# Per-slot completion semaphores for transposes and softmax-reciprocal transfers, with wait counts computed per round of the unrolled loop

A Trainium2 kernel in raw Bass, reviewed for correctness before it was run.

## The reference

~~~python
import numpy as np
import jax
import jax.numpy as jnp
def _softmax(x, axis=-1):
    return jax.nn.softmax(x, axis=axis)
def _gelu(x):
    return jax.nn.gelu(x, approximate=True)
def _silu(x):
    return jax.nn.silu(x)
def _sigmoid(x):
    return jax.nn.sigmoid(x)
def _layernorm(x, axis=-1, eps=1e-05):
    m = jnp.mean(x, axis=axis, keepdims=True)
    v = jnp.var(x, axis=axis, keepdims=True)
    return (x - m) / jnp.sqrt(v + eps)
def _scatter_add(tgt, idx, src, axis=0):
    return tgt.at[idx].add(src)
def _segment_sum(src, seg, n):
    return jax.ops.segment_sum(src, seg, n)
kernel_name = 'mk_conv_seq_d2_conv_nchw512_r4_034d18'
def setup_inputs(seed: int=0):
    np.random.seed(seed)
    _w = jnp.asarray
    def _rec_inputs():
        import jax
        import jax.numpy as jnp
        _gk = jax.random.key(seed)
        x = -0.0003929 + 0.9999 * jax.random.normal(jax.random.fold_in(_gk, 1), (32, 128, 32, 32), jnp.float32)
        return x
    x = _rec_inputs()
    def _L0_conv_setup():
        import jax, jax.numpy as jnp
        import numpy as np
        N, C, H, W = (32, 128, 32, 32)
        D = C // 2
        def _conv1x1(x, Wt, bt):
            return jnp.einsum('nchw,oc->nohw', x, Wt) + bt[None, :, None, None]
        key = jax.random.key(seed)
        ks = jax.random.split(key, 7)
        s = 0.05
        return {'x': jax.random.normal(ks[0], (N, C, H, W), jnp.float32), 'W_theta': jax.random.normal(ks[1], (D, C), jnp.float32) * s, 'b_theta': jax.random.normal(ks[2], (D,), jnp.float32) * s, 'W_phi': jax.random.normal(ks[3], (D, C), jnp.float32) * s, 'b_phi': jax.random.normal(ks[4], (D,), jnp.float32) * s, 'W_fuse': jax.random.normal(ks[5], (C, C), jnp.float32) * s, 'b_fuse': jax.random.normal(ks[6], (C,), jnp.float32) * s}
    _L0_conv_all = _L0_conv_setup()
    _L0_conv_in = {k: v for k, v in _L0_conv_all.items() if k in ('W_theta', 'b_theta', 'W_phi', 'b_phi', 'W_fuse', 'b_fuse')}
    del _L0_conv_all
    def _L1_conv_setup():
        import jax, jax.numpy as jnp
        import numpy as np
        NUM_GROUPS = 32
        EPS = 1e-05
        def group_norm(x, w, b):
            B, C, H, W = x.shape
            xg = x.reshape(B, NUM_GROUPS, C // NUM_GROUPS, H, W)
            mean = jnp.mean(xg, axis=(2, 3, 4), keepdims=True)
            var = jnp.var(xg, axis=(2, 3, 4), keepdims=True)
            xg = (xg - mean) * jax.lax.rsqrt(var + EPS)
            xn = xg.reshape(B, C, H, W)
            return xn * w[None, :, None, None] + b[None, :, None, None]
        def conv1x1(x, w, b):
            return jnp.einsum('bchw,oc->bohw', x, w) + b[None, :, None, None]
        key = jax.random.key(seed)
        ks = jax.random.split(key, 10)
        C = 128
        x = jax.random.normal(ks[0], (4, C, 16, 16), dtype=jnp.float32)
        s = 1.0 / np.sqrt(C)
        return {'x': x, 'gn_w': jnp.ones((C,), jnp.float32), 'gn_b': jnp.zeros((C,), jnp.float32), 'q_w': jax.random.normal(ks[1], (C, C), jnp.float32) * s, 'q_b': jax.random.normal(ks[2], (C,), jnp.float32) * 0.01, 'k_w': jax.random.normal(ks[3], (C, C), jnp.float32) * s, 'k_b': jax.random.normal(ks[4], (C,), jnp.float32) * 0.01, 'v_w': jax.random.normal(ks[5], (C, C), jnp.float32) * s, 'v_b': jax.random.normal(ks[6], (C,), jnp.float32) * 0.01, 'p_w': jax.random.normal(ks[7], (C, C), jnp.float32) * s, 'p_b': jax.random.normal(ks[8], (C,), jnp.float32) * 0.01}
    _L1_conv_all = _L1_conv_setup()
    _L1_conv_in = {k: v for k, v in _L1_conv_all.items() if k in ('gn_w', 'gn_b', 'q_w', 'q_b', 'k_w', 'k_b', 'v_w', 'v_b', 'p_w', 'p_b')}
    del _L1_conv_all
    return {'x': x, 'L0_conv_W_theta': _L0_conv_in['W_theta'], 'L0_conv_b_theta': _L0_conv_in['b_theta'], 'L0_conv_W_phi': _L0_conv_in['W_phi'], 'L0_conv_b_phi': _L0_conv_in['b_phi'], 'L0_conv_W_fuse': _L0_conv_in['W_fuse'], 'L0_conv_b_fuse': _L0_conv_in['b_fuse'], 'L1_conv_gn_w': _L1_conv_in['gn_w'], 'L1_conv_gn_b': _L1_conv_in['gn_b'], 'L1_conv_q_w': _L1_conv_in['q_w'], 'L1_conv_q_b': _L1_conv_in['q_b'], 'L1_conv_k_w': _L1_conv_in['k_w'], 'L1_conv_k_b': _L1_conv_in['k_b'], 'L1_conv_v_w': _L1_conv_in['v_w'], 'L1_conv_v_b': _L1_conv_in['v_b'], 'L1_conv_p_w': _L1_conv_in['p_w'], 'L1_conv_p_b': _L1_conv_in['p_b']}
def reference(x, L0_conv_W_theta, L0_conv_b_theta, L0_conv_W_phi, L0_conv_b_phi, L0_conv_W_fuse, L0_conv_b_fuse, L1_conv_gn_w, L1_conv_gn_b, L1_conv_q_w, L1_conv_q_b, L1_conv_k_w, L1_conv_k_b, L1_conv_v_w, L1_conv_v_b, L1_conv_p_w, L1_conv_p_b):
    import jax
    import jax.numpy as jnp
    def _L0_conv_ref(x, W_theta, b_theta, W_phi, b_phi, W_fuse, b_fuse):
        import jax, jax.numpy as jnp
        import numpy as np
        N, C, H, W = (32, 128, 32, 32)
        D = C // 2
        def _conv1x1(x, Wt, bt):
            return jnp.einsum('nchw,oc->nohw', x, Wt) + bt[None, :, None, None]
        n, c, h, w = x.shape
        theta = _conv1x1(x, W_theta, b_theta)
        phi = _conv1x1(x, W_phi, b_phi)
        d = theta.shape[1]
        hw = h * w
        t = theta.reshape(n, d, hw)
        p = phi.reshape(n, d, hw)
        g = x.reshape(n, c, hw)
        scale = 1.0 / np.sqrt(float(d))
        f = jnp.einsum('ndq,ndk->nqk', t, p) * scale
        f = jax.nn.softmax(f, axis=-1)
        attn = jnp.einsum('nqk,nck->ncq', f, g).reshape(n, c, h, w)
        return x + _conv1x1(attn, W_fuse, b_fuse)
    def _L1_conv_ref(x, gn_w, gn_b, q_w, q_b, k_w, k_b, v_w, v_b, p_w, p_b):
        import jax, jax.numpy as jnp
        import numpy as np
        NUM_GROUPS = 32
        EPS = 1e-05
        def group_norm(x, w, b):
            B, C, H, W = x.shape
            xg = x.reshape(B, NUM_GROUPS, C // NUM_GROUPS, H, W)
            mean = jnp.mean(xg, axis=(2, 3, 4), keepdims=True)
            var = jnp.var(xg, axis=(2, 3, 4), keepdims=True)
            xg = (xg - mean) * jax.lax.rsqrt(var + EPS)
            xn = xg.reshape(B, C, H, W)
            return xn * w[None, :, None, None] + b[None, :, None, None]
        def conv1x1(x, w, b):
            return jnp.einsum('bchw,oc->bohw', x, w) + b[None, :, None, None]
        h_ = group_norm(x, gn_w, gn_b)
        q = conv1x1(h_, q_w, q_b)
        k = conv1x1(h_, k_w, k_b)
        v = conv1x1(h_, v_w, v_b)
        b, c, h, w = q.shape
        n = h * w
        q = q.reshape(b, c, n).transpose(0, 2, 1)
        k = k.reshape(b, c, n)
        scores = jnp.einsum('bic,bcj->bij', q, k) * c ** (-0.5)
        attn = jax.nn.softmax(scores, axis=-1)
        v = v.reshape(b, c, n)
        h_out = jnp.einsum('bcj,bij->bci', v, attn).reshape(b, c, h, w)
        return x + conv1x1(h_out, p_w, p_b)
    def _gn(v, G=32, eps=1e-05):
        B_, C_, H_, W_ = v.shape
        g = v.reshape(B_, G, C_ // G, H_, W_)
        m = jnp.mean(g, axis=(2, 3, 4), keepdims=True)
        s = jnp.var(g, axis=(2, 3, 4), keepdims=True)
        return ((g - m) / jnp.sqrt(s + eps)).reshape(v.shape)
    def _ln_c(v, eps=1e-06):
        m = jnp.mean(v, axis=1, keepdims=True)
        s = jnp.var(v, axis=1, keepdims=True)
        return (v - m) / jnp.sqrt(s + eps)
    def _ln_t(v, eps=1e-05):
        m = jnp.mean(v, axis=-1, keepdims=True)
        s = jnp.var(v, axis=-1, keepdims=True)
        return (v - m) / jnp.sqrt(s + eps)
    def _to_tokens(v):
        B_, C_, H_, W_ = v.shape
        return v.reshape(B_, C_, H_ * W_).transpose(0, 2, 1)
    def _from_tokens(t, like):
        B_, C_, H_, W_ = like.shape
        return t.transpose(0, 2, 1).reshape(B_, C_, H_, W_)
    x = _L0_conv_ref(x, L0_conv_W_theta, L0_conv_b_theta, L0_conv_W_phi, L0_conv_b_phi, L0_conv_W_fuse, L0_conv_b_fuse)
    x = _L1_conv_ref(x, L1_conv_gn_w, L1_conv_gn_b, L1_conv_q_w, L1_conv_q_b, L1_conv_k_w, L1_conv_k_b, L1_conv_v_w, L1_conv_v_b, L1_conv_p_w, L1_conv_p_b)
    return x
_drawn_inputs = setup_inputs
def setup_inputs(seed=0):
    import zlib
    import numpy as np
    out = dict(_drawn_inputs(seed))
    spreads = {'L1_conv_gn_w': (1.0, 0.2), 'L1_conv_gn_b': (0.0, 0.1)}
    factors = {'L0_conv_W_theta': 3.288,
     'L0_conv_b_theta': 8.0,
     'L0_conv_W_phi': 3.277,
     'L0_conv_b_phi': 64.0,
     'L1_conv_q_b': 44.133,
     'L1_conv_k_b': 64.0,
     'L1_conv_v_b': 5.284,
     'L1_conv_p_b': 5.476}
    for name, (base, spread) in spreads.items():
        noise = np.random.default_rng([zlib.crc32(name.encode()), seed]).standard_normal(out[name].shape)
        drawn = base * np.exp(spread * noise) if base else spread * noise
        out[name] = jnp.asarray(drawn.astype(out[name].dtype))
    for name, factor in factors.items():
        out[name] = (out[name] * factor).astype(out[name].dtype)
    return out
~~~

## The kernel before

This version failed with a semaphore race:

~~~text
SemaphoreRace: Pool (I-7023) waits for semaphore $119 pair_transposed >= 16, which can be met by SP (I-72) (incremented it to 16) and also by SP (I-76) (incremented it to 32): on hardware the wait may pass after either.
~~~

~~~python
from contextlib import ExitStack
from collections import namedtuple
import concourse.bass as bass
from concourse import mybir
F32 = mybir.dt.float32
F32R = mybir.dt.float32r
F16 = mybir.dt.float16
ALU = mybir.AluOpType
ACT = mybir.ActivationFunctionType
AX = mybir.AxisListType
C = 128
D = 64
P = 128
HALF = 512
EPS = 1e-5
GROUPS = 32
SLOTS = 16
PHASE = 8
GROUP = 4
RING = 3
CAST_LAG = 4
PV_LAG = 8
OUT_LAG = 12
E_SCALE = 32768.0
UNITS = {0: "v0", 1: "gn1", 2: "gn2", 3: "v1", 5: "k0", 6: "k1", 7: "q0", 8: "w0", 9: "q1", 10: "w1",
         11: "tp0", 13: "tp1"}
X_SLOT = 4
X_LO_SLOTS = (7, 9)
XS_SLOT = 1
XR_SLOT = 6
H_SLOT = 3
H_LO_SLOTS = (4, 5)
PHI_SLOTS = {12: "tp0", 14: "tp1"}
INS = ["x", "w_theta_t", "w_phi_t", "w_fuse_t", "q_w_t", "k_w_t", "p_w_t", "v_w", "vectors", "group_avg"]
B_TP, B_FUSE, B_Q, B_K, B_V, B_P, GN_W, GN_B = range(8)
It = namedtuple("It", "i like")
def attention_pair(nc: bass.Bass, x, w_theta_t, w_phi_t, w_fuse_t, q_w_t, k_w_t, p_w_t, v_w, vectors,
                   group_avg_in, y):
    NB, _, N = x.shape
    KB = N // P
    assert N == PHASE * P == 2 * HALF and NB >= 8
    def tile_at(g):
        i, s = divmod(g, SLOTS)
        return int(0 <= i < NB) if s < PHASE else int(1 <= i <= NB)
    def group_at(g):
        return int(g % GROUP == GROUP - 1 and tile_at(g))
    def unit_at(g):
        i, s = divmod(g, SLOTS)
        name = UNITS.get(s)
        if name in ("tp0", "tp1"):
            return int(-1 <= i <= NB - 2)
        if name in ("v0", "v1"):
            return int(0 <= i < NB)
        return int(name is not None and 1 <= i <= NB)
    def kind_at(kinds):
        return lambda g: int(UNITS.get(g % SLOTS, "-")[0] in kinds and unit_at(g))
    tp_at, direct_at, values_at = kind_at("t"), kind_at("tqk"), kind_at("vw")
    def gn1_at(g):
        return int(UNITS.get(g % SLOTS) == "gn1" and unit_at(g))
    def h_at(g):
        i, s = divmod(g, SLOTS)
        return int(s == H_SLOT and 1 <= i <= NB)
    def x_at(g):
        i, s = divmod(g, SLOTS)
        return int(s == X_SLOT and -1 <= i <= NB - 2)
    def out0_at(g):
        return int(group_at(g - OUT_LAG + 3) and (g - OUT_LAG) % SLOTS < PHASE)
    def out1_at(g):
        return int(group_at(g - OUT_LAG + 3) and (g - OUT_LAG) % SLOTS >= PHASE)
    def count(what, i, s):
        return sum(what(g) for g in range(-SLOTS, SLOTS * i + s))
    def before(what, it, s):
        if isinstance(it.i, int):
            return count(what, it.i, s)
        here_, next_ = count(what, it.like, s), count(what, it.like + 1, s)
        per = next_ - here_
        off = here_ - it.like * per
        return it.i * per + off if off >= 0 else it.i * per - (-off)
    def here(what, it, s):
        return bool(what(SLOTS * it.like + s))
    def ring(it, s):
        return count(tile_at, it.like, s) % RING
    def or_none(value):
        return max(value, 0) if isinstance(value, int) else value
    LOOPED = (NB - 3 - 2) // RING * RING
    def iterations(eng, body, first):
        for i in range(first, 2):
            body(It(i, i))
        with eng.Fori(0, LOOPED // RING) as j:
            for n in range(RING):
                body(It(j * RING + (2 + n), 2 + n))
        for i in range(2 + LOOPED, NB + 2):
            body(It(i, i))
    with ExitStack() as ctx:
        def sb(name, shape, dt=F32):
            return ctx.enter_context(nc.sbuf_tensor(name, shape, dt))
        def ps(name, shape):
            return ctx.enter_context(nc.psum_tensor(name, shape, F32))
        def sem(name):
            return ctx.enter_context(nc.semaphore(name))
        group_avg = sb("group_avg_sb", [P, P])
        vec = sb("vec", [C, 8])
        vec_ready = sb("vec_ready", [C, 3])
        neg_half = sb("neg_half", [C, 1])
        w_tp = sb("w_tp", [C, C])
        w_f = sb("w_f", [C, C])
        w_q = sb("w_q", [C, C])
        w_k = sb("w_k", [C, C])
        p_t = sb("p_t", [C, C])
        v_n = sb("v_n", [C, C])
        w_pv = sb("w_pv", [C, C])
        w_hl = {n: sb(f"w_{n}_hl", [C, 2, C], F32R) for n in ("tp", "f", "q", "k", "pv")}
        xs = sb("xs", [C, N])
        xr = sb("xr", [C, N])
        x1 = sb("x1", [C, N])
        x1_res = sb("x1_res", [C, N])
        y_sb = sb("y_sb", [C, N])
        x_hi, x_lo = sb("x_hi", [C, N], F32R), sb("x_lo", [C, N], F32R)
        h = sb("h", [C, N])
        h_hi, h_lo = sb("h_hi", [C, N], F32R), sb("h_lo", [C, N], F32R)
        theta2 = sb("theta2", [C, N], F32R)
        phi2 = sb("phi2", [C, 2, N], F32R)
        q_hi, q_lo = sb("q_hi", [C, N], F32R), sb("q_lo", [C, N], F32R)
        k_hi, k_lo = sb("k_hi", [C, N], F32R), sb("k_lo", [C, N], F32R)
        v_hi = [sb(f"v_hi{n}", [P, KB, C], F32R) for n in range(2)]
        v_lo = [sb(f"v_lo{n}", [P, KB, C], F32R) for n in range(2)]
        pair = sb("pair", [P, RING, 2, N], F16)
        pair_t = sb("pair_t", [P, RING, 2 * KB, P], F16)
        et = [sb(f"et{n}", [P, 2, KB, HALF], F32R) for n in range(2)]
        neg_max, den, rden = sb("neg_max", [P, 4]), sb("den", [P, 2, GROUP]), sb("rden", [P, 2, GROUP])
        rden_row = sb("rden_row", [P, 2, HALF])
        rden_dram = nc.dram_tensor("rden_dram", (2, P, GROUP), F32).ap()
        stats, mean_var, gmv = sb("stats", [C, 2, 6]), sb("mean_var", [C, 2]), sb("gmv", [C, 2])
        dev, dev2, gvar, gvar_eps, rstd = (sb(n, [C, 1]) for n in ("dev", "dev2", "gvar", "gvar_eps", "rstd"))
        gn_a, gn_t, gn_b = (sb(n, [C, 1]) for n in ("gn_a", "gn_t", "gn_b"))
        s_ps = ps("s_ps", [P, RING, N])
        o_ps = ps("o_ps", [C, HALF])
        m_ps = ps("m_ps", [C, HALF])
        s_wload0 = sem("layer0_weights_loaded")
        s_wload = sem("other_weights_loaded")
        s_const = sem("constants_set")
        s_scaled = sem("weights_scaled")
        s_wpv = sem("w_pv_product")
        s_wpv_sb = sem("w_pv_copied")
        s_whi = sem("weights_hi")
        s_weights = sem("weights_split")
        s_xs = sem("xs_loaded")
        s_xr = sem("xr_loaded")
        s_copy = [sem(f"x1_res_copied{n}") for n in range(2)]
        s_store = [sem(f"y_stored{n}") for n in range(2)]
        s_scores = sem("scores_ready")
        s_max = sem("neg_max_ready")
        s_exp = sem("exp_ready")
        s_pair_hi = sem("pair_hi_ready")
        s_pair = sem("pair_ready")
        s_pair_t = sem("pair_transposed")
        s_et = sem("et_ready")
        s_rden = sem("rden_ready")
        s_rden_dram = sem("rden_in_dram")
        s_rden_row = sem("rden_row_loaded")
        s_pv = sem("value_product_ready")
        s_taken = sem("value_product_taken")
        s_out = sem("output_ready")
        s_unit = sem("unit_ready")
        s_evac = sem("unit_taken_by_act")
        s_theta = sem("theta_hi_ready")
        s_direct = sem("unit_hi_lo_ready")
        s_phi = sem("phi_twice")
        s_values = sem("values_hi_lo_ready")
        s_xhi = sem("x_hi_ready")
        s_xsplit = sem("x_split")
        s_stats = sem("bn_stats_ready")
        s_mv = sem("mean_var_ready")
        s_dev, s_dev2 = sem("dev_ready"), sem("dev2_ready")
        s_veps, s_rstd, s_gna, s_gnt = (sem(n) for n in ("veps_ready", "rstd_ready", "gn_a_ready", "gn_t_ready"))
        s_gn = sem("gn_affine_ready")
        s_hhi = sem("h_hi_ready")
        s_h32 = sem("h_ready")
        s_carrier = sem("wait_carrier")
        s_h = sem("h_split")
        block = ctx.enter_context(nc.Block())
        LOADS0 = ((w_tp[:, 0:D], w_theta_t), (w_tp[:, D:C], w_phi_t), (vec[:, :], vectors), (w_f[:, :], w_fuse_t))
        LOADS = ((p_t[:, :], p_w_t), (v_n[:, :], v_w), (w_q[:, :], q_w_t),
                 (w_k[:, :], k_w_t), (group_avg[:, :], group_avg_in))
        SPLITS = (("tp", w_tp), ("f", w_f), ("q", w_q), ("k", w_k), ("pv", w_pv))
        @block.sync
        def _(sp):
            sp.dma_start(xs[:, :], x[0]).then_inc(s_xs, 16)
            for dst, src in LOADS0:
                sp.dma_start(dst, src).then_inc(s_wload0, 16)
            for dst, src in LOADS:
                sp.dma_start(dst, src).then_inc(s_wload, 16)
            def batch(t, b):
                return t[b] if isinstance(b, int) else t[bass.ds(b, 1)].rearrange("a c n -> c (a n)")
            def transposes(it, s):
                t = s - 2
                if not here(tile_at, it, t):
                    return
                n, r = before(tile_at, it, t), ring(it, t)
                sp.wait_ge(s_pair, n + 1)
                sp.wait_ge(s_et, or_none(n + 1 - RING))
                sp.sem_inc(s_carrier)
                sp.dma_start_transpose(pair_t[:, r, :, :],
                                       pair[:, r, :, :].rearrange("q a n -> q (a n)")).then_inc(s_pair_t, 16)
            def reciprocals_out(it, s):
                first = s - 5
                if not (first % GROUP == 0 and here(tile_at, it, first)):
                    return
                n, g = before(group_at, it, first), first // GROUP % 2
                sp.wait_ge(s_rden, n + 1)
                sp.wait_ge(s_rden_row, or_none(16 * n - 16))
                sp.dma_start(rden_dram[g], rden[:, g, :]).then_inc(s_rden_dram, 16)
            def reciprocals_in(it, s):
                first = s - 6
                if not (first % GROUP == 0 and here(tile_at, it, first)):
                    return
                n, g = before(group_at, it, first), first // GROUP % 2
                sp.wait_ge(s_rden_dram, 16 * n + 16)
                sp.wait_ge(s_taken, or_none(n - 1))
                sp.dma_start(rden_row[:, g, :],
                             rden_dram[g].rearrange("q t -> (q t)").partition_broadcast(P)).then_inc(s_rden_row, 16)
            def image_loads(it, s):
                i = it.i
                if s == XS_SLOT and here(x_at, it, X_SLOT) and it.like != -1:
                    sp.wait_ge(s_xsplit, 2 * before(x_at, it, 0))
                    sp.sem_inc(s_carrier)
                    sp.dma_start(xs[:, :], batch(x, i + 1)).then_inc(s_xs, 16)
                if s == XR_SLOT and here(out0_at, it, OUT_LAG):
                    sp.wait_ge(s_out, before(group_at, it, -PHASE))
                    sp.sem_inc(s_carrier)
                    sp.dma_start(xr[:, :], batch(x, i)).then_inc(s_xr, 16)
            def stores(it, s):
                if s not in (OUT_LAG - PHASE, OUT_LAG - PHASE + GROUP):
                    return
                half = (s - OUT_LAG + PHASE) // GROUP
                cols = slice(half * HALF, (half + 1) * HALF)
                if here(out1_at, it, s):
                    sp.wait_ge(s_out, before(group_at, it, s + 1 - OUT_LAG + 3))
                    sp.sem_inc(s_carrier)
                    sp.dma_start(batch(y, it.i - 2)[:, cols], y_sb[:, cols]).then_inc(s_store[half], 16)
                if here(h_at, it, H_SLOT):
                    sp.wait_ge(s_out, before(group_at, it, s + 1 - OUT_LAG + 3))
                    sp.dma_start(x1_res[:, cols], x1[:, cols]).then_inc(s_copy[half], 16)
            def phi_copies(it, s):
                unit = next((u for u, name in UNITS.items() if name == PHI_SLOTS.get(s)), None)
                if unit is None or not here(tp_at, it, unit):
                    return
                half = int(UNITS[unit][-1])
                cols = slice(half * HALF, (half + 1) * HALF)
                sp.wait_ge(s_direct, before(direct_at, it, unit) + 1)
                sp.dma_start(phi2[0:D, :, cols].bitcast(F32), phi2[D:C, :, cols].bitcast(F32)).then_inc(s_phi, 16)
            def body(it):
                for s in range(SLOTS):
                    transposes(it, s)
                    reciprocals_out(it, s)
                    reciprocals_in(it, s)
                    image_loads(it, s)
                    stores(it, s)
                    phi_copies(it, s)
            iterations(sp, body, first=-1)
            for half in range(2):
                sp.wait_ge(s_store[half], 16 * NB)
        @block.tensor
        def _(pe):
            pe.wait_ge(s_weights, 2)
            def product(out, terms, start=True, stop=True):
                for n, (lhs_t, rhs) in enumerate(terms):
                    mm = pe.matmul(out, lhs_t, rhs, start=start and n == 0, stop=stop and n == len(terms) - 1)
                return mm
            def scores(it, s, half):
                if not here(tile_at, it, s):
                    return
                if half == 0:
                    pe.wait_ge(s_pair, or_none(before(tile_at, it, s) + 1 - RING))
                    if s == 0:
                        pe.wait_ge(s_phi, 16 * before(tp_at, it, 0))
                    if s == PHASE:
                        pe.wait_ge(s_direct, before(direct_at, it, PHASE))
                    if s == PHASE + GROUP:
                        pe.wait_ge(s_direct, before(direct_at, it, 10))
                out = s_ps[:, ring(it, s), half * HALF:(half + 1) * HALF]
                t = s % PHASE
                qs, ks = slice(t * P, (t + 1) * P), slice(half * HALF, (half + 1) * HALF)
                if s < PHASE:
                    mm = product(out, [(theta2[:, qs], phi2[:, 0, ks]), (theta2[:, qs], phi2[:, 1, ks])])
                else:
                    mm = product(out, [(q_hi[:, qs], k_hi[:, ks]), (q_hi[:, qs], k_lo[:, ks]),
                                       (q_lo[:, qs], k_hi[:, ks])])
                if half == 1:
                    mm.then_inc(s_scores, 1)
            def values(it, s):
                quarter = (s - PV_LAG) % GROUP
                first = s - PV_LAG - quarter
                if not here(tile_at, it, first):
                    return
                layer = int(first % SLOTS >= PHASE)
                if quarter == 0:
                    pe.wait_ge(s_et, before(tile_at, it, first + GROUP))
                    if first % PHASE == 0:
                        pe.wait_ge(s_values, before(values_at, it, 4 if first == 0 else first + PHASE - 1))
                    pe.wait_ge(s_taken, before(group_at, it, first))
                g = first // GROUP % 2
                for kb in (2 * quarter, 2 * quarter + 1):
                    mm = product(o_ps[:, :], [(v_hi[layer][:, kb, :], et[g][:, 0, kb, :]),
                                              (v_lo[layer][:, kb, :], et[g][:, 0, kb, :]),
                                              (v_hi[layer][:, kb, :], et[g][:, 1, kb, :])],
                                 start=kb == 0, stop=kb == KB - 1)
                if quarter == 3:
                    mm.then_inc(s_pv, 1)
            def unit(it, s):
                if not here(unit_at, it, s):
                    return
                name = UNITS[s]
                pe.wait_ge(s_evac, before(unit_at, it, s))
                pe.wait_ge(s_direct, before(direct_at, it, s))
                pe.wait_ge(s_values, before(values_at, it, s))
                if name == "gn1":
                    pe.wait_ge(s_mv, before(gn1_at, it, s) + 1)
                    mm = pe.matmul(m_ps[:, 0:2], group_avg[:, :], mean_var[:, :], start=True, stop=True)
                elif name == "gn2":
                    pe.wait_ge(s_dev2, before(gn1_at, it, s))
                    mm = pe.matmul(m_ps[:, 0:1], group_avg[:, :], dev2[:, :], start=True, stop=True)
                else:
                    half = int(name[-1])
                    if name[0] in "tv":
                        images = before(x_at, it, s if name[0] == "t" else 0)
                        pe.wait_ge(s_xsplit, 2 * images - 1 + half)
                        hi, lo, w = x_hi, x_lo, w_hl["tp" if name[0] == "t" else "f"]
                    else:
                        pe.wait_ge(s_h, 2 * before(h_at, it, s) - 1 + half)
                        hi, lo, w = h_hi, h_lo, w_hl[{"k": "k", "q": "q", "w": "pv"}[name[0]]]
                    if name[0] in "vw":
                        for b in range(GROUP):
                            px = slice((GROUP * half + b) * P, (GROUP * half + b + 1) * P)
                            mm = product(m_ps[:, b * C:(b + 1) * C], [(hi[:, px], w[:, 0, :]), (lo[:, px], w[:, 0, :]),
                                                                      (hi[:, px], w[:, 1, :])])
                    else:
                        px = slice(half * HALF, (half + 1) * HALF)
                        mm = product(m_ps[:, :], [(w[:, 0, :], hi[:, px]), (w[:, 0, :], lo[:, px]),
                                                  (w[:, 1, :], hi[:, px])])
                mm.then_inc(s_unit, 1)
            def body(it):
                for s in range(SLOTS):
                    scores(it, s, 0)
                    scores(it, s, 1)
                    unit(it, s)
                    values(it, s)
            body(It(-1, -1))
            pe.wait_ge(s_wload, 16 * len(LOADS))
            pe.matmul(o_ps[:, 0:C], v_n[:, :], p_t[:, :], start=True, stop=True)
            pe.matmul(o_ps[:, C:C + 1], p_t[:, :], vec[:, B_V:B_V + 1], start=True, stop=True).then_inc(s_wpv, 1)
            body(It(0, 0))
            pe.wait_ge(s_weights, len(SPLITS))
            iterations(pe, body, first=1)
        @block.scalar
        def _(act):
            act.wait_ge(s_wload0, 16 * len(LOADS0))
            nc.scalar.activation(w_tp[:, 0:D], w_tp[:, 0:D], ACT.Copy, scale=D ** -0.5).then_inc(s_scaled, 1)
            nc.scalar.activation(vec_ready[0:D, 0:1], vec[0:D, B_TP:B_TP + 1], ACT.Copy,
                                 scale=D ** -0.5).then_inc(s_scaled, 1)
            nc.scalar.activation(vec_ready[D:C, 0:1], vec[D:C, B_TP:B_TP + 1], ACT.Copy).then_inc(s_scaled, 1)
            nc.scalar.activation(w_f[:, :], w_f[:, :], ACT.Copy, scale=1 / E_SCALE).then_inc(s_scaled, 1)
            act.wait_ge(s_scaled, 4)
            def take_unit(it, s):
                if not here(unit_at, it, s):
                    return
                name = UNITS[s]
                act.wait_ge(s_unit, before(unit_at, it, s) + 1)
                if name == "gn1":
                    nc.scalar.activation(gmv[:, :], m_ps[:, 0:2], ACT.Copy).then_inc(s_evac, 1)
                    return
                if name == "gn2":
                    nc.scalar.activation(gvar[:, :], m_ps[:, 0:1], ACT.Identity,
                                         bias=gmv[:, 1:2]).then_inc(s_evac, 1)
                    return
                half = int(name[-1])
                cols = slice(half * HALF, (half + 1) * HALF)
                if name[0] == "t":
                    act.wait_ge(s_scores, before(tile_at, it, PHASE))
                    nc.scalar.activation(theta2[0:D, cols], m_ps[0:D, :], ACT.Identity,
                                         bias=vec_ready[0:D, 0:1]).then_inc(s_theta, 1)
                    nc.scalar.activation(phi2[D:C, 0, cols], m_ps[D:C, :], ACT.Identity,
                                         bias=vec_ready[D:C, 0:1]).then_inc(s_evac, 1)
                elif name[0] in "vw":
                    act.wait_ge(s_pv, or_none(before(group_at, it, 0 if name[0] == "w" else -PHASE)))
                    nc.scalar.activation(v_hi[int(name[0] == "w")][:, GROUP * half:GROUP * (half + 1), :],
                                         m_ps[:, :].rearrange("p (b c) -> p b c", b=GROUP),
                                         ACT.Copy).then_inc(s_evac, 1)
                else:
                    act.wait_ge(s_scores, before(tile_at, it, 0))
                    hi, bias = (q_hi, vec_ready[:, 1:2]) if name[0] == "q" else (k_hi, vec[:, B_K:B_K + 1])
                    nc.scalar.activation(hi[:, cols], m_ps[:, :], ACT.Identity, bias=bias).then_inc(s_evac, 1)
            def inputs_hi(it, s):
                if here(h_at, it, s):
                    act.wait_ge(s_gn, before(h_at, it, s) + 1)
                    act.wait_ge(s_unit, before(unit_at, it, 0))
                    nc.scalar.activation(h_hi[:, :], x1[:, :], ACT.Identity, scale=gn_a[:, 0:1],
                                         bias=gn_b[:, 0:1]).then_inc(s_hhi, 1)
                if here(x_at, it, s):
                    act.wait_ge(s_xs, 16 * (before(x_at, it, s) + 1))
                    act.wait_ge(s_unit, before(unit_at, it, X_SLOT))
                    nc.scalar.activation(x_hi[:, :], xs[:, :], ACT.Copy).then_inc(s_xhi, 1)
            def exponentials(it, s):
                t = s - 1
                if not here(tile_at, it, t):
                    return
                n, r, g = before(tile_at, it, t), ring(it, t), t // GROUP % 2
                act.wait_ge(s_max, n + 1)
                if t % GROUP == 0:
                    act.wait_ge(s_rden, or_none(before(group_at, it, t) - 1))
                nc.scalar.activation(s_ps[:, r, :], s_ps[:, r, :], ACT.Exp, bias=neg_max[:, t % 4:t % 4 + 1],
                                     accum_out=den[:, g, t % GROUP:t % GROUP + 1]).then_inc(s_exp, 1)
            def pair_hi(it, s):
                t = s - 1
                if not here(tile_at, it, t):
                    return
                n, r = before(tile_at, it, t), ring(it, t)
                act.wait_ge(s_exp, n + 1)
                act.wait_ge(s_pair_t, or_none(16 * n + 16 - 16 * RING))
                nc.scalar.activation(pair[:, r, 0, :], s_ps[:, r, :], ACT.Copy, scale=E_SCALE).then_inc(s_pair_hi, 1)
            def body(it):
                for s in range(SLOTS):
                    exponentials(it, s)
                    pair_hi(it, s)
                    take_unit(it, s)
                    inputs_hi(it, s)
            body(It(-1, -1))
            act.wait_ge(s_wload, 16 * len(LOADS))
            nc.scalar.activation(w_q[:, :], w_q[:, :], ACT.Copy, scale=C ** -0.5).then_inc(s_scaled, 1)
            nc.scalar.activation(vec_ready[:, 1:2], vec[:, B_Q:B_Q + 1], ACT.Copy,
                                 scale=C ** -0.5).then_inc(s_scaled, 1)
            act.wait_ge(s_wpv, 1)
            nc.scalar.activation(w_pv[:, :], o_ps[:, 0:C], ACT.Copy, scale=1 / E_SCALE).then_inc(s_wpv_sb, 1)
            nc.scalar.activation(vec_ready[:, 2:3], o_ps[:, C:C + 1], ACT.Identity,
                                 bias=vec[:, B_P:B_P + 1]).then_inc(s_scaled, 1)
            act.wait_ge(s_scaled, 7)
            iterations(act, body, first=0)
        @block.vector
        def _(dve):
            def split_weights(n):
                name, w = SPLITS[n]
                nc.vector.tensor_copy(w_hl[name][:, 0, :], w[:, :]).then_inc(s_whi, 1)
                dve.wait_ge(s_whi, n + 1)
                nc.vector.tensor_tensor(w_hl[name][:, 1, :], w[:, :], w_hl[name][:, 0, :].bitcast(F32),
                                        ALU.subtract).then_inc(s_weights, 1)
            dve.wait_ge(s_scaled, 1)
            split_weights(0)
            dve.wait_ge(s_scaled, 4)
            split_weights(1)
            def maxima(it, s):
                t = s - 1
                if not here(tile_at, it, t):
                    return
                dve.wait_ge(s_scores, before(tile_at, it, t) + 1)
                nc.vector.tensor_reduce(neg_max[:, t % 4:t % 4 + 1], s_ps[:, ring(it, t), :], AX.X, ALU.max,
                                        negate=True).then_inc(s_max, 1)
            def pair_lo(it, s):
                t = s - 2
                if not here(tile_at, it, t):
                    return
                r = ring(it, t)
                dve.wait_ge(s_pair_hi, before(tile_at, it, t) + 1)
                nc.vector.scalar_tensor_tensor(out=pair[:, r, 1, :], in0=s_ps[:, r, :], scalar=E_SCALE,
                                               in1=pair[:, r, 0, :], op0=ALU.mult,
                                               op1=ALU.subtract).then_inc(s_pair, 1)
            def reciprocals(it, s):
                first = s - 5
                if not (first % GROUP == 0 and here(tile_at, it, first)):
                    return
                n, g = before(group_at, it, first), first // GROUP % 2
                dve.wait_ge(s_exp, before(tile_at, it, first + GROUP))
                dve.wait_ge(s_rden_dram, or_none(16 * n - 16))
                nc.vector.reciprocal(rden[:, g, :], den[:, g, :]).then_inc(s_rden, 1)
            def normalised(it, s):
                first = s - OUT_LAG
                half, g = first // GROUP % 2, first // GROUP % 2
                cols = slice(half * HALF, (half + 1) * HALF)
                if not (here(out0_at, it, s) or here(out1_at, it, s)):
                    return
                n = before(group_at, it, first)
                dve.wait_ge(s_pv, n + 1)
                dve.wait_ge(s_rden_row, 16 * n + 16)
                if here(out0_at, it, s):
                    dve.wait_ge(s_h32, before(h_at, it, s))
                    dve.wait_ge(s_hhi, before(h_at, it, s))
                    dve.wait_ge(s_copy[half], 16 * before(h_at, it, s))
                else:
                    m = before(lambda g: out1_at(g) and (g - OUT_LAG) // GROUP % 2 == half, it, s)
                    dve.wait_ge(s_store[half], 16 * m)
                to = x1 if here(out0_at, it, s) else y_sb
                nc.vector.tensor_tensor(to[:, cols].rearrange("c (t q) -> c t q", t=GROUP),
                                        o_ps[:, :].rearrange("c (t q) -> c t q", t=GROUP),
                                        rden_row[:, g, :].rearrange("c (q t) -> c t q", t=GROUP),
                                        ALU.mult).then_inc(s_taken, 1)
            def outputs(it, s):
                first = s - OUT_LAG
                half = first // GROUP % 2
                cols = slice(half * HALF, (half + 1) * HALF)
                if here(out0_at, it, s):
                    dve.wait_ge(s_taken, before(group_at, it, first) + 1)
                    dve.wait_ge(s_xr, 16 * (before(lambda g: out0_at(g) and (g - OUT_LAG) // GROUP % 2 == half, it, s) + 1))
                    nc.vector.scalar_tensor_tensor(out=x1[:, cols], in0=x1[:, cols], scalar=vec[:, B_FUSE:B_FUSE + 1],
                                                   in1=xr[:, cols], op0=ALU.add, op1=ALU.add).then_inc(s_out, 1)
                if here(out1_at, it, s):
                    dve.wait_ge(s_taken, before(group_at, it, first) + 1)
                    m = before(lambda g: out1_at(g) and (g - OUT_LAG) // GROUP % 2 == half, it, s)
                    dve.wait_ge(s_copy[half], 16 * (m + 1))
                    nc.vector.scalar_tensor_tensor(out=y_sb[:, cols], in0=y_sb[:, cols], scalar=vec_ready[:, 2:3],
                                                   in1=x1_res[:, cols], op0=ALU.add, op1=ALU.add).then_inc(s_out, 1)
            def statistics(it, s):
                if not here(out0_at, it, s):
                    return
                half = (s - OUT_LAG) // GROUP % 2
                n = before(out0_at, it, s)
                dve.wait_ge(s_out, before(group_at, it, s - OUT_LAG) + 1)
                nc.vector.bn_stats(stats[:, half, :], x1[:, half * HALF:(half + 1) * HALF]).then_inc(s_stats, 1)
                if half == 1:
                    dve.wait_ge(s_stats, n + 1)
                    dve.sem_inc(s_carrier)
                    nc.vector.bn_aggr(mean_var[:, :], stats[:, :, :].rearrange("p a b -> p (a b)")).then_inc(s_mv, 1)
            def unit_lo(it, s):
                s = s - 1
                if here(values_at, it, s):
                    name = UNITS[s % SLOTS]
                    half, layer = int(name[-1]), int(name[0] == "w")
                    part = slice(GROUP * half, GROUP * (half + 1))
                    dve.wait_ge(s_evac, before(unit_at, it, s) + 1)
                    nc.vector.tensor_tensor(v_lo[layer][:, part, :], m_ps[:, :].rearrange("p (b c) -> p b c", b=GROUP),
                                            v_hi[layer][:, part, :].bitcast(F32), ALU.subtract).then_inc(s_values, 1)
                if not here(direct_at, it, s):
                    return
                name = UNITS[s % SLOTS]
                cols = slice(int(name[-1]) * HALF, (int(name[-1]) + 1) * HALF)
                if name[0] == "t":
                    dve.wait_ge(s_theta, before(tp_at, it, s) + 1)
                    nc.vector.scalar_tensor_tensor(out=theta2[D:C, cols], in0=m_ps[0:D, :],
                                                   scalar=vec_ready[0:D, 0:1], in1=theta2[0:D, cols].bitcast(F32),
                                                   op0=ALU.add, op1=ALU.subtract)
                    hi, lo, bias, rows = phi2[D:C, 0, cols], phi2[D:C, 1, cols], vec_ready[D:C, 0:1], slice(D, C)
                elif name[0] == "q":
                    hi, lo, bias, rows = q_hi[:, cols], q_lo[:, cols], vec_ready[:, 1:2], slice(0, C)
                else:
                    hi, lo, bias, rows = k_hi[:, cols], k_lo[:, cols], vec[:, B_K:B_K + 1], slice(0, C)
                dve.wait_ge(s_evac, before(unit_at, it, s) + 1)
                nc.vector.scalar_tensor_tensor(out=lo, in0=m_ps[rows, :], scalar=bias, in1=hi.bitcast(F32),
                                               op0=ALU.add, op1=ALU.subtract).then_inc(s_direct, 1)
            def body(it):
                for s in range(SLOTS):
                    maxima(it, s)
                    pair_lo(it, s)
                    normalised(it, s)
                    unit_lo(it, s)
                    reciprocals(it, s)
                    outputs(it, s)
                    statistics(it, s)
            body(It(-1, -1))
            dve.wait_ge(s_scaled, 5)
            split_weights(2)
            dve.wait_ge(s_wload, 16 * len(LOADS))
            split_weights(3)
            dve.wait_ge(s_wpv_sb, 1)
            split_weights(4)
            dve.wait_ge(s_scaled, 7)
            iterations(dve, body, first=0)
        @block.gpsimd
        def _(pool):
            nc.gpsimd.memset(neg_half[:, :], -0.5).then_inc(s_const, 1)
            pool.wait_ge(s_const, 1)
            pool.wait_ge(s_wload0, 16 * len(LOADS0))
            def scaled(*args):
                pool.sem_inc(s_carrier)
                return nc.gpsimd.tensor_scalar(*args)
            def casts(it, s):
                t = s - CAST_LAG
                if not here(tile_at, it, t):
                    return
                n, r, g = before(tile_at, it, t), ring(it, t), t // GROUP % 2
                cols = slice(t % GROUP * P, (t % GROUP + 1) * P)
                pool.wait_ge(s_pair_t, 16 * n + 16)
                if t % GROUP == 0:
                    pool.wait_ge(s_pv, or_none(before(group_at, it, t) - 1))
                scaled(et[g][:, :, :, cols].rearrange("k a b q -> k (a b) q"), pair_t[:, r, :, :], 1.0, 1.0,
                       ALU.mult, ALU.mult).then_inc(s_et, 1)
            def rest(out, in_, hi, sem):
                nc.gpsimd.tensor_tensor(out, in_, hi.bitcast(F32), ALU.subtract).then_inc(sem, 1)
            def group_norm(it, s):
                if UNITS.get(s) == "gn1" and here(unit_at, it, s):
                    n = before(h_at, it, 0)
                    pool.wait_ge(s_evac, before(unit_at, it, s) + 1)
                    nc.gpsimd.tensor_tensor(dev[:, :], mean_var[:, 0:1], gmv[:, 0:1], ALU.subtract).then_inc(s_dev, 1)
                    pool.wait_ge(s_dev, n + 1)
                    nc.gpsimd.tensor_tensor(dev2[:, :], dev[:, :], dev[:, :], ALU.mult).then_inc(s_dev2, 1)
                if UNITS.get(s) == "gn2" and here(unit_at, it, s):
                    n = before(h_at, it, 0)
                    pool.wait_ge(s_evac, before(unit_at, it, s) + 1)
                    scaled(gvar_eps[:, :], gvar[:, :], EPS, 1.0, ALU.add, ALU.mult).then_inc(s_veps, 1)
                    pool.wait_ge(s_veps, n + 1)
                    nc.gpsimd.tensor_tensor(rstd[:, :], gvar_eps[:, :], neg_half[:, :], ALU.pow).then_inc(s_rstd, 1)
                    pool.wait_ge(s_rstd, n + 1)
                    nc.gpsimd.tensor_tensor(gn_a[:, :], rstd[:, :], vec[:, GN_W:GN_W + 1], ALU.mult).then_inc(s_gna, 1)
                    pool.wait_ge(s_gna, n + 1)
                    nc.gpsimd.tensor_tensor(gn_t[:, :], gmv[:, 0:1], gn_a[:, :], ALU.mult).then_inc(s_gnt, 1)
                    pool.wait_ge(s_gnt, n + 1)
                    nc.gpsimd.tensor_tensor(gn_b[:, :], vec[:, GN_B:GN_B + 1], gn_t[:, :],
                                            ALU.subtract).then_inc(s_gn, 1)
            def inputs_lo(it, s):
                if here(h_at, it, s):
                    n = before(h_at, it, s)
                    pool.wait_ge(s_gn, n + 1)
                    scaled(h[:, :], x1[:, :], gn_a[:, 0:1], gn_b[:, 0:1], ALU.mult,
                           ALU.add).then_inc(s_h32, 1)
                if s in H_LO_SLOTS and here(h_at, it, H_SLOT):
                    half = H_LO_SLOTS.index(s)
                    cols = slice(half * HALF, (half + 1) * HALF)
                    pool.wait_ge(s_h32, before(h_at, it, s))
                    pool.wait_ge(s_hhi, before(h_at, it, s))
                    rest(h_lo[:, cols], h[:, cols], h_hi[:, cols], s_h)
                if s in X_LO_SLOTS and here(x_at, it, X_SLOT):
                    half = X_LO_SLOTS.index(s)
                    cols = slice(half * HALF, (half + 1) * HALF)
                    pool.wait_ge(s_xhi, before(x_at, it, s))
                    rest(x_lo[:, cols], xs[:, cols], x_hi[:, cols], s_xsplit)
            def body(it):
                for s in range(SLOTS):
                    casts(it, s)
                    inputs_lo(it, s)
                    group_norm(it, s)
            iterations(pool, body, first=-1)
def kernel(x, L0_conv_W_theta, L0_conv_b_theta, L0_conv_W_phi, L0_conv_b_phi, L0_conv_W_fuse, L0_conv_b_fuse,
           L1_conv_gn_w, L1_conv_gn_b, L1_conv_q_w, L1_conv_q_b, L1_conv_k_w, L1_conv_k_b, L1_conv_v_w,
           L1_conv_v_b, L1_conv_p_w, L1_conv_p_b):
    import numpy as np
    import concourse.bacc as bacc
    from concourse.bass_utils import run_bass_kernel_spmd
    x = np.asarray(x)
    nb, c, hh, ww = x.shape
    per_group = c // GROUPS
    t = lambda w: np.ascontiguousarray(np.asarray(w).T)
    arrays = {
        "x": np.ascontiguousarray(x.reshape(nb, c, hh * ww)),
        "w_theta_t": t(L0_conv_W_theta), "w_phi_t": t(L0_conv_W_phi), "w_fuse_t": t(L0_conv_W_fuse),
        "q_w_t": t(L1_conv_q_w), "k_w_t": t(L1_conv_k_w), "p_w_t": t(L1_conv_p_w),
        "v_w": np.ascontiguousarray(L1_conv_v_w),
        "vectors": np.ascontiguousarray(np.stack(
            [np.concatenate([np.asarray(L0_conv_b_theta), np.asarray(L0_conv_b_phi)])]
            + [np.asarray(v) for v in (L0_conv_b_fuse, L1_conv_q_b, L1_conv_k_b, L1_conv_v_b, L1_conv_p_b,
                                       L1_conv_gn_w, L1_conv_gn_b)], axis=1)),
        "group_avg": np.kron(np.eye(GROUPS), np.full((per_group, per_group), 1 / per_group)).astype(np.float32),
    }
    nc = bacc.Bacc("TRN2", target_bir_lowering=False, num_devices=1)
    args = [nc.dram_tensor(f"in_{n}", arrays[n].shape, F32, kind="ExternalInput").ap() for n in INS]
    out = nc.dram_tensor("out_y", (nb, c, hh * ww), F32, kind="ExternalOutput").ap()
    attention_pair(nc, *args, out)
    r = run_bass_kernel_spmd(nc, [{f"in_{n}": arrays[n] for n in INS}], core_ids=[0])
    return np.asarray(r.results[0]["out_y"]).reshape(nb, c, hh, ww)
~~~

## The change

The kernel streams 32 images through two attention layers with hand-placed semaphores, software-pipelined over 16 slots per iteration. This version gives each ring slot of the transposed softmax pair its own DMA semaphore, and each parity of the reciprocal buffers its own pair. A wait then counts only transfers on that slot. Ring-slot counts repeat every three iterations, so `before` now derives looped wait values from the round number `j`. Each SP wait also gets its own `sem_inc(s_carrier)` instruction ahead of the DMA.

~~~diff
--- before.py
+++ after.py
@@ -32,9 +32,9 @@
 H_LO_SLOTS = (4, 5)
 PHI_SLOTS = {12: "tp0", 14: "tp1"}
 INS = ["x", "w_theta_t", "w_phi_t", "w_fuse_t", "q_w_t", "k_w_t", "p_w_t", "v_w", "vectors", "group_avg"]
 B_TP, B_FUSE, B_Q, B_K, B_V, B_P, GN_W, GN_B = range(8)
-It = namedtuple("It", "i like")
+It = namedtuple("It", "i like round")
 def attention_pair(nc: bass.Bass, x, w_theta_t, w_phi_t, w_fuse_t, q_w_t, k_w_t, p_w_t, v_w, vectors,
                    group_avg_in, y):
     NB, _, N = x.shape
     KB = N // P
@@ -69,29 +69,33 @@
         return int(group_at(g - OUT_LAG + 3) and (g - OUT_LAG) % SLOTS >= PHASE)
     def count(what, i, s):
         return sum(what(g) for g in range(-SLOTS, SLOTS * i + s))
     def before(what, it, s):
+        at = count(what, it.like, s)
         if isinstance(it.i, int):
-            return count(what, it.i, s)
-        here_, next_ = count(what, it.like, s), count(what, it.like + 1, s)
-        per = next_ - here_
-        off = here_ - it.like * per
-        return it.i * per + off if off >= 0 else it.i * per - (-off)
+            return at
+        return it.round * (count(what, it.like + RING, s) - at) + at
     def here(what, it, s):
         return bool(what(SLOTS * it.like + s))
+    ORDER = {g: count(tile_at, 0, g) for g in range(-SLOTS, SLOTS * (NB + 2))}
     def ring(it, s):
-        return count(tile_at, it.like, s) % RING
+        return ORDER[SLOTS * it.like + s] % RING
+    def same_ring(it, s):
+        r = ring(it, s)
+        return lambda g: int(tile_at(g) and ORDER[g] % RING == r)
+    def same_group(s):
+        return lambda g: int(group_at(g) and g // GROUP % 2 == s // GROUP % 2)
     def or_none(value):
         return max(value, 0) if isinstance(value, int) else value
     LOOPED = (NB - 3 - 2) // RING * RING
     def iterations(eng, body, first):
         for i in range(first, 2):
-            body(It(i, i))
+            body(It(i, i, 0))
         with eng.Fori(0, LOOPED // RING) as j:
             for n in range(RING):
-                body(It(j * RING + (2 + n), 2 + n))
+                body(It(j * RING + (2 + n), 2 + n, j))
         for i in range(2 + LOOPED, NB + 2):
-            body(It(i, i))
+            body(It(i, i, 0))
     with ExitStack() as ctx:
         def sb(name, shape, dt=F32):
             return ctx.enter_context(nc.sbuf_tensor(name, shape, dt))
         def ps(name, shape):
@@ -152,13 +156,13 @@
         s_max = sem("neg_max_ready")
         s_exp = sem("exp_ready")
         s_pair_hi = sem("pair_hi_ready")
         s_pair = sem("pair_ready")
-        s_pair_t = sem("pair_transposed")
+        s_pair_t = [sem(f"pair_transposed{n}") for n in range(RING)]
         s_et = sem("et_ready")
         s_rden = sem("rden_ready")
-        s_rden_dram = sem("rden_in_dram")
-        s_rden_row = sem("rden_row_loaded")
+        s_rden_dram = [sem(f"rden_in_dram{n}") for n in range(2)]
+        s_rden_row = [sem(f"rden_row_loaded{n}") for n in range(2)]
         s_pv = sem("value_product_ready")
         s_taken = sem("value_product_taken")
         s_out = sem("output_ready")
         s_unit = sem("unit_ready")
@@ -197,29 +201,34 @@
                 if not here(tile_at, it, t):
                     return
                 n, r = before(tile_at, it, t), ring(it, t)
                 sp.wait_ge(s_pair, n + 1)
+                sp.sem_inc(s_carrier)
                 sp.wait_ge(s_et, or_none(n + 1 - RING))
                 sp.sem_inc(s_carrier)
                 sp.dma_start_transpose(pair_t[:, r, :, :],
-                                       pair[:, r, :, :].rearrange("q a n -> q (a n)")).then_inc(s_pair_t, 16)
+                                       pair[:, r, :, :].rearrange("q a n -> q (a n)")).then_inc(s_pair_t[r], 16)
             def reciprocals_out(it, s):
                 first = s - 5
                 if not (first % GROUP == 0 and here(tile_at, it, first)):
                     return
                 n, g = before(group_at, it, first), first // GROUP % 2
                 sp.wait_ge(s_rden, n + 1)
-                sp.wait_ge(s_rden_row, or_none(16 * n - 16))
-                sp.dma_start(rden_dram[g], rden[:, g, :]).then_inc(s_rden_dram, 16)
+                sp.sem_inc(s_carrier)
+                sp.wait_ge(s_rden_row[g], 16 * before(same_group(first), it, first))
+                sp.sem_inc(s_carrier)
+                sp.dma_start(rden_dram[g], rden[:, g, :]).then_inc(s_rden_dram[g], 16)
             def reciprocals_in(it, s):
                 first = s - 6
                 if not (first % GROUP == 0 and here(tile_at, it, first)):
                     return
                 n, g = before(group_at, it, first), first // GROUP % 2
-                sp.wait_ge(s_rden_dram, 16 * n + 16)
+                sp.wait_ge(s_rden_dram[g], 16 * before(same_group(first), it, first) + 16)
+                sp.sem_inc(s_carrier)
                 sp.wait_ge(s_taken, or_none(n - 1))
+                sp.sem_inc(s_carrier)
                 sp.dma_start(rden_row[:, g, :],
-                             rden_dram[g].rearrange("q t -> (q t)").partition_broadcast(P)).then_inc(s_rden_row, 16)
+                             rden_dram[g].rearrange("q t -> (q t)").partition_broadcast(P)).then_inc(s_rden_row[g], 16)
             def image_loads(it, s):
                 i = it.i
                 if s == XS_SLOT and here(x_at, it, X_SLOT) and it.like != -1:
                     sp.wait_ge(s_xsplit, 2 * before(x_at, it, 0))
@@ -239,16 +248,18 @@
                     sp.sem_inc(s_carrier)
                     sp.dma_start(batch(y, it.i - 2)[:, cols], y_sb[:, cols]).then_inc(s_store[half], 16)
                 if here(h_at, it, H_SLOT):
                     sp.wait_ge(s_out, before(group_at, it, s + 1 - OUT_LAG + 3))
+                    sp.sem_inc(s_carrier)
                     sp.dma_start(x1_res[:, cols], x1[:, cols]).then_inc(s_copy[half], 16)
             def phi_copies(it, s):
                 unit = next((u for u, name in UNITS.items() if name == PHI_SLOTS.get(s)), None)
                 if unit is None or not here(tp_at, it, unit):
                     return
                 half = int(UNITS[unit][-1])
                 cols = slice(half * HALF, (half + 1) * HALF)
                 sp.wait_ge(s_direct, before(direct_at, it, unit) + 1)
+                sp.sem_inc(s_carrier)
                 sp.dma_start(phi2[0:D, :, cols].bitcast(F32), phi2[D:C, :, cols].bitcast(F32)).then_inc(s_phi, 16)
             def body(it):
                 for s in range(SLOTS):
                     transposes(it, s)
@@ -344,13 +355,13 @@
                     scores(it, s, 0)
                     scores(it, s, 1)
                     unit(it, s)
                     values(it, s)
-            body(It(-1, -1))
+            body(It(-1, -1, 0))
             pe.wait_ge(s_wload, 16 * len(LOADS))
             pe.matmul(o_ps[:, 0:C], v_n[:, :], p_t[:, :], start=True, stop=True)
             pe.matmul(o_ps[:, C:C + 1], p_t[:, :], vec[:, B_V:B_V + 1], start=True, stop=True).then_inc(s_wpv, 1)
-            body(It(0, 0))
+            body(It(0, 0, 0))
             pe.wait_ge(s_weights, len(SPLITS))
             iterations(pe, body, first=1)
         @block.scalar
         def _(act):
@@ -415,17 +426,17 @@
                 if not here(tile_at, it, t):
                     return
                 n, r = before(tile_at, it, t), ring(it, t)
                 act.wait_ge(s_exp, n + 1)
-                act.wait_ge(s_pair_t, or_none(16 * n + 16 - 16 * RING))
+                act.wait_ge(s_pair_t[r], 16 * before(same_ring(it, t), it, t))
                 nc.scalar.activation(pair[:, r, 0, :], s_ps[:, r, :], ACT.Copy, scale=E_SCALE).then_inc(s_pair_hi, 1)
             def body(it):
                 for s in range(SLOTS):
                     exponentials(it, s)
                     pair_hi(it, s)
                     take_unit(it, s)
                     inputs_hi(it, s)
-            body(It(-1, -1))
+            body(It(-1, -1, 0))
             act.wait_ge(s_wload, 16 * len(LOADS))
             nc.scalar.activation(w_q[:, :], w_q[:, :], ACT.Copy, scale=C ** -0.5).then_inc(s_scaled, 1)
             nc.scalar.activation(vec_ready[:, 1:2], vec[:, B_Q:B_Q + 1], ACT.Copy,
                                  scale=C ** -0.5).then_inc(s_scaled, 1)
@@ -468,9 +479,9 @@
                 if not (first % GROUP == 0 and here(tile_at, it, first)):
                     return
                 n, g = before(group_at, it, first), first // GROUP % 2
                 dve.wait_ge(s_exp, before(tile_at, it, first + GROUP))
-                dve.wait_ge(s_rden_dram, or_none(16 * n - 16))
+                dve.wait_ge(s_rden_dram[g], 16 * before(same_group(first), it, first))
                 nc.vector.reciprocal(rden[:, g, :], den[:, g, :]).then_inc(s_rden, 1)
             def normalised(it, s):
                 first = s - OUT_LAG
                 half, g = first // GROUP % 2, first // GROUP % 2
@@ -478,9 +489,9 @@
                 if not (here(out0_at, it, s) or here(out1_at, it, s)):
                     return
                 n = before(group_at, it, first)
                 dve.wait_ge(s_pv, n + 1)
-                dve.wait_ge(s_rden_row, 16 * n + 16)
+                dve.wait_ge(s_rden_row[g], 16 * before(same_group(first), it, first) + 16)
                 if here(out0_at, it, s):
                     dve.wait_ge(s_h32, before(h_at, it, s))
                     dve.wait_ge(s_hhi, before(h_at, it, s))
                     dve.wait_ge(s_copy[half], 16 * before(h_at, it, s))
@@ -552,9 +563,9 @@
                     unit_lo(it, s)
                     reciprocals(it, s)
                     outputs(it, s)
                     statistics(it, s)
-            body(It(-1, -1))
+            body(It(-1, -1, 0))
             dve.wait_ge(s_scaled, 5)
             split_weights(2)
             dve.wait_ge(s_wload, 16 * len(LOADS))
             split_weights(3)
@@ -575,9 +586,9 @@
                 if not here(tile_at, it, t):
                     return
                 n, r, g = before(tile_at, it, t), ring(it, t), t // GROUP % 2
                 cols = slice(t % GROUP * P, (t % GROUP + 1) * P)
-                pool.wait_ge(s_pair_t, 16 * n + 16)
+                pool.wait_ge(s_pair_t[r], 16 * before(same_ring(it, t), it, t) + 16)
                 if t % GROUP == 0:
                     pool.wait_ge(s_pv, or_none(before(group_at, it, t) - 1))
                 scaled(et[g][:, :, :, cols].rearrange("k a b q -> k (a b) q"), pair_t[:, r, :, :], 1.0, 1.0,
                        ALU.mult, ALU.mult).then_inc(s_et, 1)
~~~

## The check

The check is the build for the chip, then a run in the instruction-level simulator with its race detector on. The run must end, and the outputs must be finite and agree with the reference within bounds. The ways it can end:

A. it passes
B. a data race: two accesses to the same memory (SBUF, PSUM or DRAM) that nothing orders, a PSUM bank conflict among them
C. a semaphore race: a wait that different increments can meet, or an increment or clear that is not ordered with a wait and can change what the wait sees
D. deadlock or hang: instructions wait on each other for ever, whether the build finds the cycle, the simulator stops, or the run times out
E. NaN or inf turns up in an output or on the way
F. wrong values: finite, but they differ from the reference by more than the check allows
G. a read of memory that was never written or still holds another tile's data, or an access out of bounds
H. the build refuses the kernel: no space, an operand or instruction that the hardware rules do not allow, or a check of the builder such as low-precision accumulation
I. the chip stops the program with an error

## The review, before the run

**Ring semaphores `s_pair_t[r]`.** Transpose n+3 reuses slot r.
- SP first waits `sp.wait_ge(s_et, or_none(n + 1 - RING))`. For tile n+3 this is n+1, so Pool's cast n, and its wait on `s_pair_t[r]`, are already past.
- ACT's wait in `pair_hi` for n+3 precedes `s_pair_hi`, then DVE's `s_pair`, which SP awaits. No second DMA on a slot can be in flight while an earlier count is awaited.

**`s_rden_dram[g]`.** The SP reader waits in program order before the next write of that parity. DVE's wait precedes `s_rden`, which gates the next write.

**`s_rden_row[g]`.** Load n+2 waits `s_taken >= n+1`, so `normalised` for group n has passed its wait. `reciprocals_out` for n+2 waits for row load n, which protects the DRAM buffer. Groups come in pairs, so parity equals group index mod 2. `same_group` is right for negative slots too: -4//4%2 = 1.

**Other DMA semaphores.**
- `s_xs`: the next load follows `s_xsplit`, after ACT's wait.
- `s_xr`: the next load follows both output halves through `s_out`.
- `s_copy[half]` and `s_store[half]`: each next DMA follows an `s_out` that comes after the DVE wait.
- `s_phi`: two copies may be in flight, but PE waits for the full 32(i+1), and the next pair depends on a later PE unit. `s_wload0` has the same all-issued form.
- `s_carrier` has several incrementers and no waiter.

**Counts in the loop.** NB=32 gives LOOPED=27, so iterations 2 to 28 are looped as nine rounds. A round has 48 tiles, 16 per ring slot, and 12 groups, 6 per parity. 48 % 3 = 0, so `ring` is fixed per unrolled body. The counts are linear there: layer-1 outputs start at (2,4) with count 0 and add 3 per round. Unit, x and h counts change only at the ends. `ORDER` covers g from -16 to 543, and `ring` is called only after `here` holds. Every `It(...)` call has three fields.

**Buffer reuse.**
- `s_ps` slot: scores n wait `s_pair >= n-2`.
- `et[g]`: casts wait for PV of group n-2.
- `o_ps`: PV waits for all earlier groups in `s_taken`.
- `m_ps`: units wait for `s_evac`, `s_direct` and `s_values`. The ACT/DVE overlap for theta and phi reads rows 0:64 and 64:128. These are different quadrants, the boundary the Trainium skill's PSUM page sets for collisions.
- `x1`: rewriting waits for `s_h32`, `s_hhi` and `s_copy[half]`.
- `v_hi`, `theta2`, `q_hi`, `k_hi`: guarded by `s_pv` or `s_scores`.
- `gmv`, `gn_a`, `h`, `mean_var`: closed through `s_gn`, `s_hhi` and `s_h32`.

**Deadlock.** Dependencies point to an earlier slot, or within a slot to an operation that does not point back. The tightest is SP at (i,8), waiting for DVE's (i,8) output. That needs PE work through slot 7 and transposes through slot 5, all issued already. PE's value product at slot 4 waits for DVE's slot-4 `normalised`, which needs PE only through slot 3. New thresholds name the same transfers as before, so no wait became stronger.

**Space.** PSUM is exactly 6+1+1 banks. SBUF comes to about 190 KB per partition. The change adds four semaphores, 52 in all.

**Numerics.** Scaled exponentials peak near 32768, inside fp16. Hi/lo splits feed the main products, `den` is fp32, and 1/32768 is folded into the value weights. The last iterations (32, 33) store images 30 and 31 and SP waits 16·NB on each half.

**Least trusted place.** The looped iterations and their register-valued waits, since the previous run stopped at tile 0 and gives no evidence about them. The added register arithmetic, `16 * before(...) + 16`, has the form already in use.

Chances: A 0.74, B 0.06, C 0.07, D 0.04, E 0.01, F 0.03, G 0.01, H 0.03, I 0.01.

Forecast: A

## The result

The version passed the check. It also gave the right result on a Trainium2 chip.

## Why

The failed run points to the main repair. Its message names a Pool wait on `pair_transposed` for 16, which is the old `16 * n + 16` at n = 0, so tile 0. The two SP increments, to 16 and to 32, are the first two transposes. SP could issue up to three transposes before any cast, because its wait was `s_et >= n + 1 - RING`. The Trainium skill's DMA page explains the danger: a transfer posts its 16 in separate steps, so a second transfer can fill the first one's count.

**Transposes.** Each slot now has its own `s_pair_t[r]`. The next user of a slot is tile n+3, whose SP wait is `s_et >= n + 1`. That increment comes from Pool's cast n, which has already passed its own wait on `s_pair_t[r]`. ACT also waits on this semaphore in `pair_hi` for tile n+3. That wait precedes `s_pair_hi`, then DVE's `s_pair`, then SP's transpose. One transfer per semaphore is therefore in flight at any wait. Without the `s_et` wait, ACT's wait would still keep transfers n and n+3 from overlapping, but transpose n+3 could be issued before cast n had passed its wait and read `pair_t`. That variant was not run.

**Reciprocals.** For `s_rden_row[g]`, load n waits `s_taken >= n - 1`, so `normalised` for group n-2 has passed its wait. SP's own wait in `reciprocals_out` stands before that load in program order. In the old form, loads n-1 and n could both be in flight on one semaphore, which by reading is the same ambiguity. The old run stopped earlier and does not show it. For `s_rden_dram[g]`, `reciprocals_in` waits for the write before the next write of that parity.

**Looped counts.** One iteration has 16 tiles, so a ring slot gets 5 or 6 of them. Three iterations have 48 tiles, exactly 16 per slot. The new line `it.round * (count(what, it.like + RING, s) - at) + at` uses that period.
- Keeping the old one-iteration slope for `same_ring` would have added 18 per round in place of 16.
- That asks for transfers not yet issued and can hang. It was not run.
- With NB = 32, LOOPED is 27. Iterations 2 to 28 run as nine rounds, where the counts are linear. The peeled iterations have round 0 and use exact counts.
- `ring` stays fixed in each unrolled body because 48 is divisible by 3.

**Shared PSUM.** DVE starts the theta remainder on `m_ps[0:D, :]` after `s_theta`, while ACT may still read `m_ps[D:C, :]`. These are different partition quadrants. The phi remainder waits for `s_evac`. A DVE read of all rows after `s_theta` alone could have collided.

**Unmarked write.** The DVE write to `theta2[D:C, cols]` carries no increment. Its reader, PE's layer-0 scores, waits for `s_phi`, whose DMA waits for `s_direct` on the next DVE instruction, so this relies on the two DVE instructions completing in order.

**Not settled.** Many edits landed together. The runs show that the old transpose semaphore failed and that the whole new version passes. They do not show whether the reciprocal split or the added `sp.sem_inc(s_carrier)` instructions were needed.

## On a chip

By the Trainium skill's DMA page, two transpose streams overlapping can corrupt data silently; the code issues every `dma_start_transpose` from SP, so there is one stream. Nothing shown says whether the simulator models that effect. This version did give the right result on a Trainium2 chip, which covers the timings that occurred there and no others.

## The review in hindsight

The forecast was right. The deciding step was the slot-reuse argument: for tile n+3 the SP wait on `s_et` is n+1, so "Pool's cast n, and its wait on `s_pair_t[r]`, are already past", together with ACT's wait lying upstream of the next transpose. The same test was then applied to most of the other DMA semaphores; `s_phi` and `s_wload0` were passed because their waits ask for everything issued so far. The second step was the count over a round, 48 tiles and 16 per slot, which closed the new `before`.

The place named as least trusted, register-valued waits in the looped iterations, held in the run.

One real gap remains. The review says `theta2` is guarded by `s_scores`, which covers its reuse, but it never says what orders the DVE write to `theta2[D:C, cols]` with PE's read. That instruction has no `then_inc`; the order rests on the following instruction's `s_direct`. The review also notes that `s_carrier` has no waiter without asking what the added increments are for.

## What to carry to other kernels

When several DMAs can be in flight and a wait does not ask for everything issued so far, give each buffer slot its own completion semaphore. Then show that the next transfer on that slot is issued only after every wait on the previous count has passed, or after its issuer has itself waited for the previous transfer. After splitting a semaphore, recount the thresholds over the period at which the slots repeat: here three iterations, since 16 tiles do not divide evenly by three slots. A race report names one semaphore, so look for the same pattern on the others.
